# A change to a kernel

A Trainium2 kernel in Tile. Each change is traced through the code before it is run; then its result is given, and at the end why.

## The inputs

From the reference program:

~~~python
kernel_name = 'mk_cond_resid_d4_seqx_r4_9d0153'
~~~

The reference program's inputs, by name, type and shape:

~~~text
x: float32 [32, 64, 1024]
itok_B_78_3631: int32 [32]
itok_B_0_15: int32 [32]
itok_B_1_14: int32 [32]
itok_B_2_6: int32 [32]
L0_cond_log_dt: float32 [64]
L0_cond_C: float32 [64, 64, 2]
L0_cond_log_A_real: float32 [64, 64]
L0_cond_A_imag: float32 [64, 64]
L0_cond_D: float32 [64]
L1_cond_weight: float32 [16, 1024, 1024]
L2_cond_weight: float32 [16, 1024, 1024]
L3_cond_W_gate: float32 [2752, 1024]
L3_cond_W_up: float32 [2752, 1024]
L3_cond_W_down: float32 [1024, 2752]
L3_cond_A_gate: float32 [1, 16, 16, 1024]
L3_cond_B_gate: float32 [1, 16, 2752, 16]
L3_cond_A_up: float32 [1, 16, 16, 1024]
L3_cond_B_up: float32 [1, 16, 2752, 16]
L3_cond_A_down: float32 [1, 16, 16, 2752]
L3_cond_B_down: float32 [1, 16, 1024, 16]
~~~

## The kernel

This version passes the check below. Parts that the changes do not touch are left out, as marked.

~~~python
import math
from collections import deque
from contextlib import ExitStack
import concourse.bass as bass
import concourse.tile as tile
from concourse import mybir
from concourse._compat import with_exitstack
F32 = mybir.dt.float32
I32 = mybir.dt.int32
AF = mybir.ActivationFunctionType
ALU = mybir.AluOpType
PE = mybir.EngineType.PE
SP = mybir.EngineType.SP
DVE = mybir.EngineType.DVE
ACT = mybir.EngineType.Activation
POOL = mybir.EngineType.Pool
P = 128
B, H, L = 32, 64, 1024
NS = 64
KT = L // P
NCK = 4
BC = B // NCK
TC = BC * H
F = 2752
FM = F // (2 * P)
FH = FM * P
REST = P // 2
BLOCKS = ((0, 2), (2, 6), (6, FM))
MB = 4
MG = 2
NG = FM // MG
EARLY = 10
OWN_ENDS = 12
LATE = 5
ROTATING = 9
HA = 4
SEG = 2
TH = TC // 2
KH = KT // 2
TQ, KQ = TH // 2, KH // 2
QP = KQ * P
R = 16
S = 32
NE = 16
NP = H // 2
PAIRS = (2, 2, 4, 4, 4, 4, 4, 4, 4)
LQ = 32
NA = P // LQ
POWERS = (0, LQ, 2 * LQ, 3 * LQ, *range(1, LQ + 1), P)
NL = len(POWERS)
KROW = 2 * P
TWO_PI = 2.0 * math.pi
MAGIC = 1.5 * 2.0**23
# ... lines 54 to 58 left out
PI_IN = 3.1415925
CO_LVAL = 0
CO_SEL = CO_LVAL + NL
CO_HALF = CO_SEL + 2 * NA
CO_SIDE = CO_HALF + 1
CO_POS = CO_SIDE + 4
CO_R = CO_POS + KT
CO_OFF = CO_R + 1
CO_BM = CO_OFF + FM + 1
CO_N = CO_BM + 2 * H
# ... lines 69 to 95 left out
):
    nc = tc.nc
    cpool = ctx.enter_context(tc.tile_pool(name="cpool", bufs=1))
    xpool = ctx.enter_context(tc.tile_pool(name="xpool", bufs=2))
    wpool = ctx.enter_context(tc.tile_pool(name="wpool", bufs=ROTATING))
    psum = ctx.enter_context(
        tc.tile_pool(name="psum", bufs=8, space=bass.MemoryType.PSUM)
    )
    dpool = ctx.enter_context(
        tc.tile_pool(name="dpool", bufs=1, space=bass.MemoryType.DRAM)
    )
    def ps_tile(name):
        return psum.tile([P, 512], F32, tag="ps", name=name)
    cst = cpool.tile([P, CO_N], F32, tag="cst", name="cst")
    bmask = cst[:, CO_BM : CO_BM + 2 * H]
    def x_tile(c):
        return xpool.tile([P, KT, TC], F32, tag="x", name=f"x{c}")
# ... lines 113 to 116 left out
    epool = first.enter_context(tc.tile_pool(name="epool", bufs=1, side="right"))
    early = [epool.tile([P, L], F32, tag=f"e{i}", name=f"early{i}") for i in range(EARLY)]
# ... lines 119 to 122 left out
    cd = dpool.tile([NCK - 1, P, H // HA, HA * KT * BC], F32, tag="cd", name="cd")
    ids_sb = cpool.tile([1, 3 * B], I32, tag="ids", name="ids_sb")
    nc.sync.dma_start(ids_sb, ids)
    loads = []
    def layers(c):
        for b in range(c * BC, (c + 1) * BC + 1):
            if b < (c + 1) * BC:
                yield 0, b
            if b > c * BC:
                yield 1, b - 1
    def adapter_id(layer, b, last):
        with ExitStack() as after:
            if len(last) > 3 and last is loads:
                after.enter_context(tc.issue_after(last[-4]))
            return nc.values_load(
                ids_sb[0:1, layer * B + b : layer * B + b + 1],
                engines=[SP],
                min_val=0,
                max_val=NE - 1,
            )
    def load_weight(e, layer, b, kt, own):
        name = f"wa{layer}_{b}_{kt}"
        wt = early.pop(0) if own else wpool.tile([P, L], F32, tag="w", name=name)
        w = (w1, w2)[layer]
        load = nc.sync.dma_start(wt, w[bass.ds(e, 1), kt].rearrange("e p f -> p (e f)"))
        return wt, load.ins
    own = {3 * i + 2 for i in range(len(early) + LATE)}
    held = {}
    def first_weights():
        rotating = [k for k in range(3 * len(own)) if k not in own][:ROTATING]
        last, at_ = [], None
        for k in sorted([*own, *rotating]):
            layer, b = list(layers(0))[k // KT]
            if at_ != k // KT:
                at_, e = k // KT, adapter_id(layer, b, last)
                last.append(None)
            held[k], last[-1] = load_weight(e, layer, b, k % KT, k in own)
            yield
    def weights():
        k = 0
        for layer, b in (at_ for c in range(NCK) for at_ in layers(c)):
            e = None
            for kt in range(KT):
                if k in held:
                    yield held.pop(k)
                else:
                    if e is None:
# ... lines 170 to 175 left out
    before = first_weights()
    def fetch(n):
        for _ in range(n):
            next(before, None)
    def places():
        lpool = first.enter_context(tc.tile_pool(name="lpool", bufs=1, side="right"))
        for i in range(LATE):
            early.append(lpool.tile([P, L], F32, tag=f"l{i}", name=f"late{i}"))
    convolution(tc, cst, consts, xt, xf, ssm, eye, lens, xs[0], cd, ps_tile, fetch, places)
    for _ in before:
        pass
    came = {}
    later = deque()
    def fill(us):
        while later and later[0][0] <= us:
            cost, f = later.popleft()
            us -= cost
            f()
    def flush():
        while later:
            later.popleft()[1]()
    last_wr = []
    def bring(c):
# ... lines 199 to 202 left out
        for q in range(4):
            t = wpool.tile([P, n * HA, KT * BC], F32, tag="w", name=f"cv{c}_{q}")
# ... lines 205 to 210 left out
    def take(c):
        n, half = H // 4, KT * BC // 2
        for q in range(4):
            t = came.pop(q)
            for i in (0, 1):
                def add(q=q, t=t, i=i):
                    rows_ = slice(i * half, (i + 1) * half)
                    xv = xs[c].rearrange("p k (b h) -> p (k b) h", h=H)
                    xv = xv[:, rows_, q * n : (q + 1) * n]
                    nc.vector.tensor_add(xv, xv, t.rearrange("p i k -> p k i")[:, rows_])
                later.append((1.0, add))
    il = cpool.tile([P, 3 * NCK], I32, tag="il", name="il")
    nc.sync.dma_start(il, ids_lora)
    rowf = cpool.tile([P, 3 * NCK], F32, tag="rowf", name="rowf")
# ... lines 225 to 227 left out
    rows_half = cpool.tile([P, NCK, 2], I32, tag="rowh", name="rows_half")
    nc.vector.tensor_copy(rows_half.rearrange("p c t -> p (c t)"), rowf[:, NCK:])
    rows = cpool.tile([P, NCK, FM + 1], I32, tag="rows", name="rows")
# ... lines 231 to 238 left out
    ypool = [
        first.enter_context(tc.tile_pool(name="ypool", bufs=1, reuse_waits="tile"))
    ]
    def adapter(layer, b):
        c, lo = b // BC, (b % BC) * H
        acc = ps_tile(f"pa{layer}_{b}")
        for kt in range(KT):
            wt = next(stream)
            for s in range(2):
                for i in range(4):
                    nc.tensor.matmul(
                        acc[i * S : (i + 1) * S, s * 256 : (s + 1) * 256],
                        xs[c][:, kt, lo + s * S : lo + (s + 1) * S],
                        wt[:, i * 256 : (i + 1) * 256],
                        start=(kt == 0 and s == 0),
                        stop=(kt == KT - 1),
                        skip_group_check=True,
                    )
        y = ypool[0].tile([P, 512], F32, tag="t", name=f"y{layer}_{b}", bufs=1)
# ... lines 258 to 260 left out
    def adapters(c):
        for layer, b in layers(c):
            yield adapter(layer, b)
    def rest_tile(i, name):
        wt = wpool.tile([P, KT, P], F32, tag="w", name=f"wr{i}_{name}")
        load = nc.sync.dma_start(wt.rearrange("p k f -> p (k f)"), wr[i])
        return wt, load.ins
    def rest_part(c, wt, ps, t0, t1):
        tokens = slice(t0, t1)
        for kt in range(KT):
            nc.tensor.matmul(
                ps[:, tokens],
                wt[:, kt, :],
                xs[c][:, kt, tokens],
                start=(kt == 0),
                stop=(kt == KT - 1),
            )
# ... lines 278 to 282 left out
    hpool = ctx.enter_context(tc.tile_pool(name="hpool", bufs=1, reuse_waits="tile"))
    gpool = ctx.enter_context(tc.tile_pool(name="gpool", bufs=2, reuse_waits="tile"))
    ypool[0] = gpool
    def gather(t, table, at_):
        nc.gpsimd.indirect_dma_start(
            out=t,
            out_offset=None,
            in_=table,
            in_offset=bass.IndirectOffsetOnAxis(ap=at_, axis=0),
        )
    def b_rows(c, piece):
        t = gpool.tile([P, 4, P], F32, tag="bgu", name=f"bgu_{c}_{piece}", bufs=1)
        gather(t.rearrange("p g f -> p (g f)"), bgu, rows[:, c, piece : piece + 1])
        return t
    apool = ctx.enter_context(
        tc.tile_pool(name="apool", bufs=MB // MG, side="right", reuse_waits="tile")
# ... lines 299 to 301 left out
    qpool = [phase.enter_context(
        tc.tile_pool(name="qpool", bufs=1, side="right", reuse_waits="tile")
    )]
    sums = [dpool.tile([7, P, 4 * QP], F32, tag=f"sums{i}", name=f"sums{i}") for i in range(2 * NG)]
    parts = [dpool.tile([4, P, 3 * QP], F32, tag=f"parts{i}", name=f"parts{i}") for i in range(2 * NG)]
    cols = []
    def columns(table, c, n, name, tags=("raw", "at")):
        raw = gpool.tile([P, BC, n, R], F32, tag=tags[0], name=f"raw_{name}", bufs=1)
# ... lines 310 to 323 left out
        def in_order():
            t = gpool.tile([P, n, BC, R], F32, tag=tags[1], name=f"at_{name}", bufs=1)
            nc.scalar.copy(t, raw.rearrange("p b n r -> p n b r"))
            return t.rearrange("p n b r -> p n (b r)")
        return in_order
    FIRST, SECOND = slice(0, P // 2), slice(P // 2, P)
    tms = {}
    for name in "gu":
        tms[name] = hpool.tile([P, 2 * H], F32, tag=f"tm_{name}", name=f"tm_{name}")
    rest1 = hpool.tile([P, TC], F32, tag="rest1", name="rest1")
    rest2 = hpool.tile([P, 2, TH], F32, tag="rest2", name="rest2")
    def pair(j):
        return slice(2 * R * j, 2 * R * (j + 1))
    def low_rank(at, n, x_of, name):
        ps = ps_tile(f"pl_{name}")[:, : 2 * H]
# ... lines 339 to 349 left out
    def low_rank_down(at, acts, name, tv, last):
        v = gpool.tile([P, 2 * H], F32, tag="tv", name=f"tv_{name}", bufs=2)
        ps = low_rank(at, len(acts), lambda i: acts[i], name)
        nc.vector.tensor_mul(v, ps, bmask)
        if tv is not None:
            nc.vector.tensor_add(v, v, tv)
        if last:
            for j in range(BC // 2):
                t = rest2[pair(j % 2), j // 2, 2 * H * (j % 2) :][:, : 2 * H]
                nc.vector.tensor_copy(t, v[pair(j)])
        return v
    def expand(bt, name, groups):
# ... lines 362 to 373 left out
        lt = gpool.tile([P, 4, TC], F32, tag="lt", name=f"lt_{name}", bufs=1)
        def take_over():
            for j, ps in enumerate(banks):
                nc.scalar.copy(
                    lt[:, :n, 2 * H * j : 2 * H * (j + 1)],
                    ps[:, : n * 2 * H].rearrange("p (i t) -> p i t", i=n),
                )
        return lt, take_over
    def sides(a11, a12, a21, a22, s1, s2, s3, s4):
        nc.vector.tensor_add(s1, a21, a22)
        nc.vector.tensor_sub(s2, s1, a11)
        nc.vector.tensor_sub(s3, a11, a21)
        nc.vector.tensor_sub(s4, a12, s2)
        return a11, a12, s4, a22, s1, s2, s3
    def stationary(w, n, s):
        a11, a12, a21, a22 = (w[i][:, k, :n, :] for i in (0, 1) for k in (0, 1))
        s1, s2, s4 = (s[:, i, :n, :] for i in range(3))
        return sides(a11, a12, a21, a22, s1, s2, a21, s4)
    def moving(b11, b12, b21, b22, t1, t2, t3, t4):
        nc.vector.tensor_sub(t1, b12, b11)
        nc.vector.tensor_sub(t2, b22, t1)
        nc.vector.tensor_sub(t3, b22, b12)
        nc.vector.tensor_sub(t4, b21, t2)
        return b11, b21, b22, t4, t1, t2, t3
    def low_rank_of(c, gi, g):
        name = f"{c}_{gi}_{g}"
        lt, copy = expand(b_rows(c, 2 * gi + g), name, [("gu"[g], i) for i in range(4)])
        return lt.rearrange("p (i m) t -> p i m t", i=2), copy
    def halves_weight(gi, g, m, i, t):
        nc.sync.dma_start(t.rearrange("p k s f -> p (k s f)"), (wg, wu)[g][i, MG * gi + m])
        return t
    def halves_sums(gi, g, m, wt):
        st = qpool[0].tile([P, 3, KH, P], F32, tag=f"s{m}", name=f"s_{gi}_{g}_{m}")
        return wt, st, stationary(wt, KH, st)
    def halves_sides(gi, g, m):
        name = f"{gi}_{g}_{m}"
        wt = []
        for i in (0, 1):
            pool, tag, bufs = (wpool, "w", ROTATING) if i or m else (gpool, "wx", 1)
            t = pool.tile([P, 2, KH, P], F32, tag=tag, name=f"wf{i}_{name}", bufs=bufs)
            wt.append(halves_weight(gi, g, m, i, t))
        return halves_sums(gi, g, m, wt)
    def keep_sums(gi, g, q, wts, sts):
# ... lines 417 to 424 left out
        if n == 1:
            t = gpool.tile([P, 1, 4, KQ, P], F32, tag="t", name=name, bufs=1)
        else:
            t = qpool[0].tile([P, 2, 4, KQ, P], F32, tag="kept", name=name, bufs=2)
# ... lines 429 to 437 left out
    def halves(c, gi, g, o, xb, sides0, early, also=lambda: None):
# ... lines 439 to 443 left out
        def kept(q):
            if q or begun is None:
                kept_first.append(keep_sums(gi, g, q, wts, sts)())
        def kept_parts():
            d = parts[2 * gi + g]
            for lo, n, at_ in ((0, 1, [wts[m][1][:, 0:1] for m in range(MG)]), (1, 3, sts)):
                to = d[lo : lo + n].rearrange("j p e -> p j e")
                nc.gpsimd.dma_start(
                    to[:, :, : 2 * QP], at_[0][:, :n].rearrange("p j k f -> p j (k f)")
                )
                with tc.issue_after(kept_first[0]):
                    nc.gpsimd.dma_start(
                        to[:, :, 2 * QP :],
                        at_[1][:, :n, KQ:].rearrange("p j k f -> p j (k f)"),
                    )
        for m in range(MG):
            ws = sides_of[m]
            def product(ps, j, start):
                for kt in range(KH):
                    nc.tensor.matmul(
                        ps,
                        ws[j][:, kt, :],
                        xb[j][:, kt, :],
                        start=start and kt == 0,
                        stop=kt == KH - 1,
                        skip_group_check=True,
                    )
# ... lines 471 to 475 left out
            u, v = (
                gpool.tile([P, 2 * TQ], F32, tag=f"u{i}", name=f"u{i}_{name}_{m}", bufs=1)
# ... lines 478 to 520 left out
    def quarters(c, gi, g, o, xb, _, early, also=lambda: None):
# ... lines 522 to 526 left out
        def load(js):
            bs, as_ = [], []
            for j in js:
                t = wpool.tile([P, 3, KQ, P], F32, tag="w", name=f"wb{j}_{name}")
# ... lines 531 to 533 left out
            for j in js:
                if j == 0:
                    t = gpool.tile([P, 4, KQ, P], F32, tag="wx", name=f"wa{j}_{name}", bufs=1)
                else:
                    t = wpool.tile([P, 4, KQ, P], F32, tag="w", name=f"wa{j}_{name}")
# ... lines 539 to 546 left out
        def unit(js, mid, copies=None):
            n = len(js)
            ws = load(js)
            def product(ps, i, start):
                for w, j, to in zip(ws, js, range(n)):
                    for k in range(KQ):
                        nc.tensor.matmul(
                            ps[:, to * TQ : (to + 1) * TQ],
                            w[i][:, k, :],
                            xb[:, j, SLOT[i], k, :],
                            start=start and k == 0 and to == 0,
                            stop=k == KQ - 1,
                            skip_group_check=True,
                        )
# ... lines 561 to 563 left out
            t = gpool.tile([P, 4, 2 * TQ], F32, tag="t", name=f"t_{name}_{js_}", bufs=1)
            c11, c12, c21, c22 = (t[:, i, : n * TQ] for i in range(4))
            u, v = (
                gpool.tile([P, 2 * TQ], F32, tag=f"u{i}", name=f"u{i}_{name}_{js_}", bufs=1)[
# ... lines 568 to 600 left out
        def quarter(t):
            return [
                t[:, i, :, q * TH : (q + 1) * TH].rearrange("p m (q n) -> p m q n", q=2)
                for i in (0, 1)
                for q in (0, 1)
            ]
        add = nc.vector.tensor_add
# ... lines 608 to 617 left out
        def rows1():
            add(c12, c12, l12)
            add(o[:, 1], o[:, 1], lt[:, 1])
# ... lines 621 to 625 left out
    def act_tile(c, gi):
        return apool.tile([P, 2, MG, TC], F32, tag="act", name=f"act_{c}_{gi}")
    def gated(c, gi, xb, sides0, between, early):
# ... lines 629 to 632 left out
        def silu():
            for i in (0, 1):
                nc.scalar.activation(act[:, i], act[:, i], AF.Silu)
        up = gpool.tile([P, 2, MG, TC], F32, tag="cu", name=f"up_{c}_{gi}", bufs=1)
        sides0 = f(c, gi, 1, up, xb, sides0, early, silu)
        act_d = apool.tile([P, MG, 4, TH], F32, tag="actd", name=f"actd_{c}_{gi}")
        ab = []
        def times_up(i):
            nc.vector.tensor_mul(act[:, i], act[:, i], up[:, i])
        def moving_act(m):
            a = act[:, :, m]
            b11, b12, b21, b22 = (a[:, h, t * TH : (t + 1) * TH] for h in (0, 1) for t in (0, 1))
            t1, t2, t3, t4 = (act_d[:, m, j] for j in range(4))
            ab.append((b11, b21, b22, t4, t1, t2, t3))
            sub = nc.vector.tensor_sub
            later.append((0.85, lambda: (sub(t1, b12, b11), sub(t2, b22, t1))))
            later.append((0.85, lambda: (sub(t3, b22, b12), sub(t4, b21, t2))))
# ... lines 650 to 654 left out
    def rest(c):
        wts, pss = [], []
        t0 = 0 if c else TH
        def load():
            i = len(wts)
            wt, ins = rest_tile(i, c)
            last_wr[:] = [ins]
            wts.append(wt)
        def products():
            i = len(pss)
            ps = ps_tile(f"pr{i}_{c}")
            rest_part(c, wts[i], ps, t0, TC)
            pss.append(ps)
        def add_to(o, ps, a, begun):
            nc.vector.tensor_add(o[:, t0:], ps[:, t0:], a[:, t0:])
            if t0:
                nc.vector.tensor_add(o[:, :t0], begun, a[:, :t0])
# ... lines 672 to 687 left out
        lt, copy = expand(bt, f"{c}_rest", (("g", 0), ("u", 1), ("u", 2), ("g", 2)))
# ... lines 689 to 703 left out
    SLOT = (0, 2, 3, 6, 4, 5, 1)
    def prepare(c, name, at):
        x_c = xs[c]
        ps = low_rank(at, KT, lambda i: x_c[:, i, :], f"{name}_{c}")
        nc.vector.tensor_mul(tms[name], ps, bmask)
    def quarters_of(c):
        return [
            xs[c][:, k * KH : (k + 1) * KH, t * TH : (t + 1) * TH]
            for k in (0, 1)
            for t in (0, 1)
        ]
    def first_moving():
        xq = quarters_of(0)
        xd = qpool[0].tile([P, 7, KH, TH], F32, tag="xd", name="xd_0")
        for i, q in enumerate((0, 2)):
            nc.scalar.copy(xd[:, 4 + i], xq[q])
        def part(b0, b1):
            t = slice(b0 * H, b1 * H)
            nc.scalar.copy(xd[:, 6, :, t], xq[3][:, :, t])
            moving(*(q[:, :, t] for q in xq), *(xd[:, i, :, t] for i in range(4)))
        return [xd[:, i] for i in (4, 5, 6, 3, 0, 1, 2)], part
    def moving_of(c):
        xq = quarters_of(c)
        xd = qpool[0].tile([P, 7, 7, KQ, TQ], F32, tag="xd", name=f"xd_{c}")
        def q_of(k, t):
            q = xq[2 * k + t].rearrange("p (k s) (t n) -> p k t s n", k=2, t=2)
            return [q[:, i] for i in (0, 1)]
        def at_(j):
            return [xd[:, j, 2 * i : 2 * i + 2] for i in (0, 1)]
        def halves_of(i):
            b11, b12, b21, b22 = (q_of(k, t)[i] for k in (0, 1) for t in (0, 1))
            moving(b11, b12, b21, b22, *(at_(j)[i] for j in (4, 5, 6, 3)))
            for j, q in zip(range(3), (b11, b21, b22)):
                nc.scalar.copy(at_(j)[i], q)
# ... lines 738 to 749 left out
    def store():
        while kept_back:
            c, h = kept_back.pop()
            end = c == NCK - 1 and h == KH - 1
            nc.scalar.dma_start(out[c, h], xs[c][:, h, :])
            (nc.sync if end else nc.scalar).dma_start(out[c, h + KH], xs[c][:, h + KH, :])
    def ffn(c, xb, sides0, others):
        x_c = xs[c]
        more_come = c + 1 < NCK
        def other(us=0.0):
            if more_come:
                fill(us)
                next(others, None)
        def down_table(block):
            m0, m1 = BLOCKS[block]
            n = 2 * (m1 - m0) + (0 if block else 2)
            return columns(ad[:, block, :, :n], c, n, f"d{block}_{c}")
        raw = deque([down_table(0)])
        loaded = [1]
        def next_at():
            t = raw.popleft()()
            if loaded[0] < len(BLOCKS):
                raw.append(down_table(loaded[0]))
            elif more_come:
                raw.append(columns(ag, c + 1, KT, f"g_{c + 1}"))
            loaded[0] += 1
            return t
        def between(i):
            if i:
                other(5.0)
            else:
                store()
        left = rest(c)
# ... lines 783 to 785 left out
        for block, (m0, m1) in enumerate(BLOCKS):
# ... lines 787 to 789 left out
            def down_sides(done=False):
# ... lines 791 to 797 left out
                wt = wpool.tile([P, 2, 2, SEG, P], F32, tag="w", name=f"wd_{name}")
# ... lines 799 to 801 left out
                st = gpool.tile([P, 3, SEG, P], F32, tag="s", name=f"s_{name}")
                down[h, s0] = stationary([wt[:, 0], wt[:, 1]], SEG, st)
            acts, ab = [], []
            def tables(i):
                nonlocal at
                between(i)
                if i == 0:
                    at = next_at()
# ... lines 810 to 812 left out
                def early():
                    if end:
                        down_sides()
                    else:
                        fill(1.3 if c else 2.6)
# ... lines 818 to 837 left out
            if block == 0:
                wl = gpool.tile([P, KH, 3, P], F32, tag="cu", name=f"wm_{c}", bufs=1)
# ... lines 840 to 842 left out
            if c == 0 and last:
                phase.close()
                qpool[0] = ctx.enter_context(
                    tc.tile_pool(name="qpool1", bufs=1, side="right", reuse_waits="tile")
# ... lines 847 to 850 left out
            if last:
                wl = gpool.tile([P, 2, 2, L // 2], F32, tag="lt", name=f"wl_{c}", bufs=1)
# ... lines 853 to 859 left out
            for h in range(KH):
# ... lines 861 to 916 left out
                u = gpool.tile([P, 3, TH], F32, tag="t", name=f"uo_{name}", bufs=1)
# ... lines 918 to 947 left out
    tables = [columns(ag, 0, KT, "g_0"), columns(au, 0, KT, "u_0", ("cu", "lt"))]
    def begin_rest(i):
        wt, ps = rest_tile(i, "first")[0], ps_tile(f"pr{i}_first")
        rest_part(0, wt, ps, 0, TH)
        nc.scalar.copy((rest1, rest2[:, 0], rest2[:, 1])[i][:, :TH], ps[:, :TH])
        return wt
    places_ = act_tile(0, "first").rearrange("p i m t -> p i (m t)")
    other_ = apool.tile([P, MG, 4, TH], F32, tag="actd", name="actd_first")
    weight_places = [
        [
            gpool.tile([P, 2, KH, P], F32, tag="wx", name="wf0_first", bufs=1),
# ... lines 959 to 965 left out
    def first_weight(m, i):
        wfs[m][i] = halves_weight(0, 0, m, i, weight_places[m][i])
    acts0 = [act_tile(0, 0)]
    p1s = hpool.tile([P, MG, TH], F32, tag="p1s", name="p1s")
# ... lines 970 to 993 left out
    begin_products(0)
    ats = [in_order() for in_order in tables]
    next(layers0)
    part(2, 3)
# ... lines 998 to 1003 left out
    for m in range(MG):
        first_weight(m, 1)
    left0 = wr0, ps_tile("pr0_0")
    rest_part(0, *left0, TH, TH + TQ)
    part(3, 4)
# ... lines 1009 to 1014 left out
def convolution(tc, cst, consts, xt, xf, ssm, eye, lens, x0, cd, ps_tile, fetch, places):
    nc = tc.nc
    NG_ = len(PAIRS)
    with ExitStack() as ctx:
        ctx.enter_context(tc.manual_schedule(engines={DVE, ACT, POOL, SP}))
        g0 = ctx.enter_context(tc.tile_pool(name="g0", bufs=1))
        making = ExitStack()
        s1 = making.enter_context(tc.tile_pool(name="s1", bufs=1, side="right"))
        dram = ctx.enter_context(
            tc.tile_pool(name="kdram", bufs=1, space=bass.MemoryType.DRAM)
        )
        par = s1.tile([P, 6 * NP], F32, tag="par", name="par")
        nc.sync.dma_start(par, ssm)
        nc.sync.dma_start(cst, consts)
        units = [(g, u) for g, n in enumerate(PAIRS) for u in range(n // 2)]
        first_unit = [units.index((g, 0)) for g in range(NG_)]
        ufs, hks = {}, {}
        def load_u(g):
            for u in range(PAIRS[g] // 2):
                i = first_unit[g] + u
                ufs[i] = g0.tile([P, HA, NCK, KT * BC], F32, tag="uf", name=f"uf{i}", bufs=6)
                nc.sync.dma_start(ufs[i], xf[:, i * HA : (i + 1) * HA])
        load_u(0)
        signs = g0.tile([P, 2, P], F32, tag="eye", name="signs")
        nc.sync.dma_start(signs, eye)
        ln = g0.tile([P, B], I32, tag="len", name="ln")
        nc.sync.dma_start(ln, lens.partition_broadcast(P))
        load_u(1)
        nc.sync.dma_start(x0, xt[:, 0])
        aim, cre, cim = (par[:, i * NP : (i + 1) * NP] for i in range(2, 5))
        dskip = par[:, 5 * NP :]
        n_small = [0]
        def small():
            n_small[0] += 1
            return s1.tile([P, NP], F32, tag=f"sm{n_small[0]}", name=f"sm{n_small[0]}")
        def col(i):
            return cst[:, i : i + 1]
        def tt(o, a, b, op):
            nc.vector.tensor_tensor(o, a, b, op)
            return o
        def ts(o, a, c0, op0, c1=None, op1=None):
            if op1 is None:
                nc.vector.tensor_scalar(o, a, c0, None, op0)
            else:
                nc.vector.tensor_scalar(o, a, c0, c1, op0, op1)
            return o
        def stt(o, a, c, b, op0, op1):
            nc.vector.scalar_tensor_tensor(o, a, c, b, op0, op1)
            return o
        def reduced(theta, k):
            ts(k, theta, 1.0 / TWO_PI, ALU.mult, MAGIC, ALU.add)
            ts(k, k, MAGIC, ALU.subtract)
            for part in (C1, C2, C3):
                stt(theta, k, -part, theta, ALU.mult, ALU.add)
            return ts(theta, theta, PI_IN, ALU.min, -PI_IN, ALU.max)
        def cosine(o, r, k):
            nc.scalar.activation(k, r, AF.Abs)
            nc.scalar.activation(o, k, AF.Sin, scale=-1.0, bias=col(CO_HALF))
        def exponential(v):
            n = v.shape[1]
            def new(name, dtype=F32):
                return s1.tile([P, n], dtype, tag=f"ex{name}", name=f"ex{name}")
# ... lines 1077 to 1089 left out
        zt = s1.tile([P, 2, NP, NL], F32, tag="zt", name="zt")
        sz = s1.tile([P, 2, NP, NA], F32, tag="sz", name="sz")
        turn = g0.tile([P, 2, NP, 2], F32, tag="turn", name="turn")
        taps = s1.tile([P, 2, NP, 2, NA], F32, tag="taps", name="taps")
        N0 = sum(PAIRS[:3])
        def raised(q0, q1):
            rho = s1.tile([P, NP - N0, NL], F32, tag="rho", name=f"rho{q0}")[:, : q1 - q0]
            for o, v in ((zt[:, 1, q0:q1], y), (rho, x)):
                tt(
                    o,
                    v[:, q0:q1].unsqueeze(2).to_broadcast([P, q1 - q0, NL]),
                    cst[:, CO_LVAL : CO_LVAL + NL].unsqueeze(1).to_broadcast([P, q1 - q0, NL]),
                    ALU.mult,
                )
            return rho
        def turned(q0, q1):
            k, r = zt[:, 0, q0:q1], zt[:, 1, q0:q1]
            cosine(k, r, k)
            nc.scalar.activation(r, r, AF.Sin)
        def sized(q0, q1, rho):
            for i in range(2):
                tt(zt[:, i, q0:q1], zt[:, i, q0:q1], rho, ALU.mult)
        def tables(q0, q1):
            n = q1 - q0
            t = s1.tile([P, 2, NP - N0, NA], F32, tag="szt", name=f"szt{q0}")
            z = [zt[:, i, q0:q1, :NA] for i in range(2)]
            s = [v[:, q0:q1].unsqueeze(2).to_broadcast([P, n, NA]) for v in (s_re, s_im)]
            for i, (a, b, op) in enumerate(((0, 1, ALU.subtract), (1, 0, ALU.add))):
                tt(t[:, 0, :n], z[a], s[0], ALU.mult)
                tt(t[:, 1, :n], z[b], s[1], ALU.mult)
                tt(sz[:, i, q0:q1], t[:, 0, :n], t[:, 1, :n], op)
        def small_tables(q0, q1):
            n = q1 - q0
            for i in range(2):
                side = cst[:, CO_SIDE + 2 * i : CO_SIDE + 2 * i + 2]
                tt(
                    taps[:, i, q0:q1],
                    sz[:, i, q0:q1].unsqueeze(2).to_broadcast([P, n, 2, NA]),
                    side.unsqueeze(1).unsqueeze(3).to_broadcast([P, n, 2, NA]),
                    ALU.mult,
                )
            z = [zt[:, i, q0:q1, NL - 1] for i in range(2)]
            nc.vector.tensor_copy(turn[:, 0, q0:q1], z[0].unsqueeze(2).to_broadcast([P, n, 2]))
            nc.vector.tensor_copy(turn[:, 1, q0:q1, 1], z[1])
            ts(turn[:, 1, q0:q1, 0], z[1], -1.0, ALU.mult)
        x, y = small(), small()
        ex = exponential(par[:, 0 : 2 * NP])
        dt, ea = ex[:, :NP], ex[:, NP:]
        stt(x, ea, -1.0, dt, ALU.mult, ALU.mult)
        tt(y, aim, dt, ALU.mult)
        rho0 = raised(0, N0)
        t, em, ep, yh, u, sh, ch, w = (small() for _ in range(8))
        nc.scalar.activation(t, x, AF.Tanh, scale=0.5)
        nc.scalar.activation(rho0, rho0, AF.Exp)
        ts(yh, y, 0.5, ALU.mult)
        reduced(yh, u)
        reduced(zt[:, 1, :N0], zt[:, 0, :N0])
        nc.scalar.activation(sh, yh, AF.Sin)
        cosine(ch, yh, w)
        turned(0, N0)
        ts(em, t, -1.0, ALU.mult, 1.0, ALU.add)
        nc.vector.reciprocal(em, em)
# ... lines 1152 to 1184 left out
        nc.scalar.activation(m0, r2, AF.Sqrt)
        sized(0, N0, rho0)
        acr, neg, sg = w, t, em
        stt(acr, cr, -1.0, cr, ALU.mult, ALU.max)
# ... lines 1189 to 1208 left out
        tt(s_im, q, sg, ALU.add)
        tables(0, N0)
        kps = dram.tile([H, KROW], F32, tag="kp", name="kp")
        zero = g0.tile([P, 2, max(PAIRS), 2, B], F32, tag="t", name="zero")
# ... lines 1213 to 1215 left out
        lnf = g0.tile([P, B], F32, tag="lnf", name="lnf")
        mask = g0.tile([P, NCK, KT, BC], F32, tag="mask", name="mask")
        maskf = mask.rearrange("p c k b -> p (c k b)")
        nc.gpsimd.tensor_copy(lnf, ln)
        powers = {}
        def new_powers(g, u):
            i = first_unit[g] + u
            m = s1.tile([P, 2, 2, 2, NA, LQ], F32, tag="m", name=f"m{i}")
            zs = g0.tile([P, 2, 2, P + 1], F32, tag="zs", name=f"zs{i}", bufs=6)
            powers[i] = zs
            q = sum(PAIRS[:g]) + 2 * u
            def add():
                nc.gpsimd.tensor_copy(zs[:, :, :, 0], sz[:, :, q : q + 2, 0])
                m_ = m.rearrange("p c j i a b -> p c j i (a b)")
                tt(zs[:, 0, :, 1:], m_[:, 0, :, 0], m_[:, 1, :, 1], ALU.subtract)
                tt(zs[:, 1, :, 1:], m_[:, 0, :, 1], m_[:, 1, :, 0], ALU.add)
            return m, q, add
        def products(g, u):
            m, q, add = new_powers(g, u)
            for j in range(2):
                for a in range(NA):
                    for c in range(2):
                        nc.scalar.activation(
                            m[:, c, j, :, a],
                            zt[:, :, q + j, NA : NA + LQ],
                            AF.Copy,
                            scale=sz[:, c, q + j, a : a + 1],
                        )
            return add
        def products_now(g, u):
            m, q, add = new_powers(g, u)
            for j in range(2):
                for c in range(2):
                    tt(
                        m[:, c, j],
                        zt[:, :, q + j, NA : NA + LQ].unsqueeze(2).to_broadcast([P, 2, NA, LQ]),
                        sz[:, c, q + j].unsqueeze(1).unsqueeze(3).to_broadcast([P, 2, NA, LQ]),
                        ALU.mult,
                    )
            add()
        states = {}
        def inputs(g):
            n, q0, i0 = PAIRS[g], sum(PAIRS[:g]), first_unit[g]
            ps = ps_tile(f"pk{g}")[: 2 * NA, : n * LQ].rearrange("a (q b) -> a q b", b=LQ)
            for j in range(n):
                for i in range(2):
                    nc.tensor.matmul(
                        ps[:, j],
                        taps[:, i, q0 + j].rearrange("p s a -> p (s a)"),
                        powers[i0 + j // 2][:, i, j % 2, :LQ],
                        start=(j == 0 and i == 0),
                        stop=False,
                        skip_group_check=True,
                    )
            nc.tensor.matmul(
                ps[:, :, 0],
                cst[:, CO_SEL : CO_SEL + 2 * NA],
                dskip[:, q0 : q0 + n],
                start=False,
                stop=True,
                skip_group_check=True,
            )
            ks = g0.tile([2 * NA, max(PAIRS), LQ], F32, tag="ks", name=f"ks{g}")[:, :n]
            nc.scalar.copy(ks, ps)
            kp = kps[2 * q0 : 2 * (q0 + n), P:].rearrange("(q s) (a b) -> s a q b", s=2, b=LQ)
            for s in range(2):
                nc.scalar.dma_start(kp[s], ks[s * NA : (s + 1) * NA])
            es = []
            for u in range(n // 2):
                zs = powers[i0 + u]
                ps = ps_tile(f"pt{i0 + u}").rearrange("p (j i t) -> p j i t", j=2, i=2)
                for j in range(2):
                    for i in range(2):
                        nc.tensor.matmul(
                            ps[:, j, i],
                            zs[:, i, j, :P],
                            signs[:, i],
                            start=(i == 0 and j == 0),
                            stop=True,
                            skip_group_check=True,
                        )
                e = g0.tile([P, 2, 2, P], F32, tag="e", name=f"e{i0 + u}", bufs=2)
                nc.scalar.copy(e, ps)
                es.append(e)
            xg = g0.tile([P, KT - 1, max(PAIRS), 2, B], F32, tag="xg", name=f"xg{g}", bufs=2)
            xg = xg[:, :, :n]
            states[g] = xg
            nv = (KT - 1) * B
            for j in range(n):
                ps = ps_tile(f"pv{q0 + j}")
                uf = ufs[i0 + j // 2]
                for i in range(2):
                    for side in range(2):
                        half = slice(side * NS, (side + 1) * NS)
                        nc.tensor.matmul(
                            ps[half, i * nv : (i + 1) * nv],
                            es[j // 2][:, j % 2, i, half],
                            uf[:, 2 * (j % 2) + side, :, : (KT - 1) * BC],
                            start=(i == 0),
                            stop=True,
                            skip_group_check=True,
                        )
                nc.scalar.copy(
                    xg[:, :, j].rearrange("p k i (c b) -> p (i c) k b", b=BC),
                    ps[:, : 2 * nv].rearrange("p (i k b) -> p i k b", k=KT - 1, b=BC),
                )
        def load_taps(g):
            for u in range(PAIRS[g] // 2):
                i = first_unit[g] + u
                hks[i] = g0.tile([P, HA, P], F32, tag="hk", name=f"hk{i}", bufs=3)
                nc.sync.dma_start(
                    hks[i],
                    bass.AP(
                        tensor=kps.tensor,
                        offset=kps[i * HA : i * HA + 1, 1:2].offset,
                        ap=[[1, P], [KROW, HA], [1, P]],
                    ),
                )
        def swapped(v):
            ap = [list(d) for d in v.ap]
            offset = v.offset + ap[-2][0]
            ap[-2][0] = -ap[-2][0]
            return bass.AP(tensor=v.tensor, offset=offset, ap=ap)
        def scan(g):
            n = PAIRS[g]
            xg = states[g]
            q0 = sum(PAIRS[:g])
            w = turn[:, :, q0 : q0 + n].rearrange("p c q i -> p c (q i)")
            w = w.unsqueeze(3).to_broadcast([P, 2, 2 * n, B])
            for k in range(1, KT - 1):
                t = g0.tile([P, 2, max(PAIRS), 2, B], F32, tag="t", name=f"t{g}_{k}")[:, :, :n]
# ... lines 1347 to 1356 left out
        def outputs(g):
            out = []
            for u in range(PAIRS[g] // 2):
                i_ = first_unit[g] + u
                banks = [ps_tile(f"py{i_}_{s}").rearrange("p (j t) -> p j t", j=2) for s in range(2)]
                uf, hk, zs, xg = ufs.pop(i_), hks.pop(i_), powers.pop(i_), states[g]
                for j in range(2):
                    for side in range(2):
                        nc.tensor.matmul(
                            banks[side][:, j],
                            hk[:, 2 * j + side],
                            uf[:, 2 * j + side].rearrange("p c e -> p (c e)"),
                            start=(j == 0),
                            stop=False,
                            skip_group_check=True,
                        )
                for j in range(2):
                    for i in range(2):
                        for side in range(2):
                            half = slice(side * NS, (side + 1) * NS)
                            nc.tensor.matmul(
                                banks[side][:, j].rearrange(
                                    "p (c k b) -> p c k b", c=NCK, b=BC
                                )[:, :, 1:],
                                zs[half, i, j, 1:],
                                xg[half, :, 2 * u + j, i].rearrange(
                                    "p k (c b) -> p c k b", b=BC
                                ),
                                start=False,
                                stop=(i == 1),
                                skip_group_check=True,
                            )
                out.append((i_, banks))
            return out
        def taken(i_, banks):
            ha = i_ * HA
            tmp = g0.tile([P, NCK, 2, 2, KT * BC], F32, tag="tmp", name=f"tmp{i_}", bufs=2)
            for side in range(2):
                tt(
                    tmp[:, :, :, side].rearrange("p c j e -> p j c e"),
                    banks[side].rearrange("p j (c e) -> p j c e", c=NCK),
                    maskf.rearrange("p (c e) -> p c e", c=NCK)
                    .unsqueeze(1)
                    .to_broadcast([P, 2, NCK, KT * BC]),
                    ALU.mult,
                )
            xv = x0.rearrange("p k (b h) -> p k b h", h=H)[:, :, :, ha : ha + HA]
            tv = tmp[:, 0].rearrange("p j s (k b) -> p k b (j s)", b=BC)
            tt(xv, xv, tv, ALU.add)
            nc.sync.dma_start(
                cd.rearrange("c p g e -> p c g e")[:, :, i_],
                tmp[:, 1:].rearrange("p c j s e -> p c (j s e)"),
            )
        def after(g, todo):
            steps = scan(g) if 0 <= g < NG_ else iter(())
            for i, _ in enumerate(steps):
                for f in todo.pop(i, ()):
                    f()
            for i in sorted(todo):
                for f in todo[i]:
                    f()
        load_u(2)
        fetch(10)
        products_now(0, 0)
        add1 = products(1, 0)
        small_tables(0, N0)
        rho1 = raised(N0, NP)
        inputs(0)
        load_taps(0)
        add1()
        reduced(zt[:, 1, N0:], zt[:, 0, N0:])
        nc.vector.tensor_tensor(
            mask,
            lnf.rearrange("p (c b) -> p c b", c=NCK).unsqueeze(2).to_broadcast([P, NCK, KT, BC]),
            cst[:, CO_POS : CO_POS + KT].unsqueeze(1).unsqueeze(3).to_broadcast([P, NCK, KT, BC]),
            ALU.is_gt,
        )
        add20 = products(2, 0)
        inputs(1)
        load_taps(1)
        fetch(2)
        nc.scalar.activation(rho1, rho1, AF.Exp)
        turned(N0, NP)
        add21 = products(2, 1)
        after(0, {2: [add20], 5: [add21]})
        for it in range(NG_):
            done = outputs(it)
            if it + 3 == NG_:
                making.close()
                places()
            more = it + 3 < NG_
            todo = {1: [lambda: taken(*done[0])]}
            if len(done) > 1:
                todo[3] = [lambda: taken(*done[1])]
            if more and it:
                adds = [products(it + 3, u) for u in range(PAIRS[it + 3] // 2)]
            if it + 2 < NG_:
                inputs(it + 2)
            if more and not it:
                todo[2] = [lambda: sized(N0, NP, rho1), lambda: tables(N0, NP)]
                todo[4] = [lambda: small_tables(N0, NP)]
                after(1, todo)
                for u in range(PAIRS[3] // 2):
                    products(3, u)()
            elif more:
                for u, add in enumerate(adds):
                    todo.setdefault((2, 5)[u], []).append(add)
            if more:
                load_u(it + 3)
            if it or not more:
                after(it + 1, todo)
            if it + 2 < NG_:
                load_taps(it + 2)
            fetch(2 if it < 3 else 0 if it + 3 < NG_ else 99)
def _constants(np):
    p = np.arange(P)
    c = np.zeros((P, CO_N), np.float32)
    c[:, CO_LVAL : CO_LVAL + NL] = POWERS
    c[0, CO_SEL] = c[1, CO_SEL + NA] = 1.0
    c[:, CO_HALF] = 0.5 * np.pi
    side = p[:, None] // NS == np.arange(2)
# ... lines 1478 to 1483 left out
def _layouts(np, v):
# ... lines 1485 to 1488 left out
    def states(a):
        return a.reshape(NP, 2, NS).transpose(1, 2, 0).reshape(P, NP)
    c = v["L0_cond_C"]
    ssm = np.concatenate(
        [
# ... lines 1494 to 1497 left out
            states(c[..., 1]),
            np.concatenate([v["L0_cond_D"].reshape(NP, 2).T, np.zeros((P - 2, NP), np.float32)]),
        ],
        axis=1,
    )
    eye = np.stack([np.eye(P), -np.eye(P)], axis=1).astype(np.float32)
    def adapters(w):
        w = w.reshape(NE, KT, 4, S, KT, P)
        return w.transpose(0, 4, 5, 2, 1, 3).reshape(NE, KT, P, L)
    def halves(w, axis):
        w = np.moveaxis(w, axis, 0)
        return w[: 2 * FH].reshape(2, FM, P, -1), w[2 * FH :]
    def hidden(w):
        w, left = halves(w, 0)
        w = w.reshape(2, FM, P, KT, P).transpose(0, 1, 4, 3, 2).reshape(2, FM, P, L)
        left = left.reshape(-1, KT, P).transpose(2, 1, 0)
        return w, left[:, :, :P], left[:, :, P:]
# ... lines 1515 to 1517 left out
    def quarters(w):
        w = w.reshape(2, NG, MG, P, 2, 2, QP)
        w = np.stack([w[0, :, :, :, 0], w[0, :, :, :, 1], w[1, :, :, :, 1]], axis=1)
        return np.concatenate([w[:, :, 0, :, 0], w[:, :, 0, :, 1], w[:, :, 1, :, 1]], axis=3)
    wq = np.stack([quarters(wg), quarters(wu)], axis=1).reshape(2 * NG, 3, P, 3 * QP)
    wd, left = halves(v["L3_cond_W_down"], 1)
# ... lines 1524 to 1526 left out
    def a_columns(a):
        return a[0].reshape(NE, R, KT, P).transpose(0, 3, 2, 1)
    ag, au = a_columns(v["L3_cond_A_gate"]), a_columns(v["L3_cond_A_up"])
    a, left = halves(v["L3_cond_A_down"][0].reshape(NE * R, F), 1)
    a = a.reshape(2, FM, P, NE, R).transpose(3, 2, 0, 1, 4)
    ad = np.zeros((NE, len(BLOCKS), P, 2 * MB, R), np.float32)
    for i, (m0, m1) in enumerate(BLOCKS):
        n = 2 * (m1 - m0)
        ad[:, i, :, :n] = a[:, :, :, m0:m1].reshape(NE, P, n, R)
    left = left.reshape(P + REST, NE, R).transpose(1, 0, 2)
# ... lines 1537 to 1539 left out
    def b_rows(b):
        b, left = halves(b[0].transpose(1, 0, 2).reshape(F, NE * R), 0)
        b = b.reshape(2, NG, MG, P, NE * R).transpose(1, 4, 0, 2, 3)
        return b.reshape(NG, NE * R, 2 * MG, P), left.T
# ... lines 1544 to 1579 left out
def kernel(**inputs):
    import numpy as np
    import concourse.bacc as bacc
    from concourse.bass_utils import run_bass_kernel_spmd
    arrays = _layouts(np, {k: np.asarray(a) for k, a in inputs.items()})
    nc = bacc.Bacc("TRN2", target_bir_lowering=False, num_devices=1)
    args = [
        nc.dram_tensor(
# ... lines 1588 to 1591 left out
    out = nc.dram_tensor("out_y", (NCK, KT, P, TC), F32, kind="ExternalOutput").ap()
# ... lines 1593 to 1601 left out
~~~

## The check

Each version is built for the chip and then run in the instruction-level simulator with its race detector on. The run must end, and the outputs must be finite and agree with the reference within bounds. A version can fail by a data race, a semaphore race, a deadlock, NaN or inf, wrong values, a read of memory that it has not written, or a refusal by the build. The simulator fills memory that was never written with NaN and refuses most reads of bytes that still belong to an earlier tile. Tile gives a tile its slot at its first write; tiles of one tag take their slots in the order in which the code first writes them, while other ready work may be reordered; a deadlock over slots is found when the kernel is built. The race detector takes semaphore waits and drains, with what follows from them, as order. Queue order serves between TensorE's matmuls and transposes, except in the row-tile case below; on another engine it does not order a compute instruction's write after an earlier compute instruction's read, whatever the distance. It also counts as data races, when nothing orders them, two engines on one PSUM bank and 32-partition quadrant, reads included; two matmuls from different row tiles of one tiling mode into one bank and quadrant; and two Pool instructions in which different Q7 cores both read or both write the same 16 partitions, the cores being counted from each operand's start partition. A wait on an engine's compute instruction covers its earlier compute instructions. Most reads of SBUF or PSUM bytes last written under another tensor's name are refused, padding included.

## Change 1, to the kernel above

~~~diff
--- before.py
+++ after.py
@@ -29,9 +29,9 @@
 MB = 4
 MG = 2
 NG = FM // MG
-EARLY = 10
+EARLY = 9
 OWN_ENDS = 12
-LATE = 5
+LATE = 7
 ROTATING = 9
 HA = 4
 SEG = 2
@@ -1220,7 +1220,7 @@
         powers = {}
         def new_powers(g, u):
             i = first_unit[g] + u
-            m = s1.tile([P, 2, 2, 2, NA, LQ], F32, tag="m", name=f"m{i}")
+            m = s1.tile([P, 2, 2, 2, NA, LQ], F32, tag="m", name=f"m{i}", bufs=2)
             zs = g0.tile([P, 2, 2, P + 1], F32, tag="zs", name=f"zs{i}", bufs=6)
             powers[i] = zs
             q = sum(PAIRS[:g]) + 2 * u
@@ -1256,6 +1256,23 @@
         states = {}
         def inputs(g):
             n, q0, i0 = PAIRS[g], sum(PAIRS[:g]), first_unit[g]
+            es = []
+            for u in range(n // 2):
+                zs = powers[i0 + u]
+                ps = ps_tile(f"pt{i0 + u}").rearrange("p (j i t) -> p j i t", j=2, i=2)
+                for j in range(2):
+                    for i in range(2):
+                        nc.tensor.matmul(
+                            ps[:, j, i],
+                            zs[:, i, j, :P],
+                            signs[:, i],
+                            start=(i == 0 and j == 0),
+                            stop=True,
+                            skip_group_check=True,
+                        )
+                e = g0.tile([P, 2, 2, P], F32, tag="e", name=f"e{i0 + u}", bufs=2)
+                nc.scalar.copy(e, ps)
+                es.append(e)
             ps = ps_tile(f"pk{g}")[: 2 * NA, : n * LQ].rearrange("a (q b) -> a q b", b=LQ)
             for j in range(n):
                 for i in range(2):
@@ -1280,23 +1297,6 @@
             kp = kps[2 * q0 : 2 * (q0 + n), P:].rearrange("(q s) (a b) -> s a q b", s=2, b=LQ)
             for s in range(2):
                 nc.scalar.dma_start(kp[s], ks[s * NA : (s + 1) * NA])
-            es = []
-            for u in range(n // 2):
-                zs = powers[i0 + u]
-                ps = ps_tile(f"pt{i0 + u}").rearrange("p (j i t) -> p j i t", j=2, i=2)
-                for j in range(2):
-                    for i in range(2):
-                        nc.tensor.matmul(
-                            ps[:, j, i],
-                            zs[:, i, j, :P],
-                            signs[:, i],
-                            start=(i == 0 and j == 0),
-                            stop=True,
-                            skip_group_check=True,
-                        )
-                e = g0.tile([P, 2, 2, P], F32, tag="e", name=f"e{i0 + u}", bufs=2)
-                nc.scalar.copy(e, ps)
-                es.append(e)
             xg = g0.tile([P, KT - 1, max(PAIRS), 2, B], F32, tag="xg", name=f"xg{g}", bufs=2)
             xg = xg[:, :, :n]
             states[g] = xg
@@ -1418,12 +1418,12 @@
         load_u(2)
         fetch(10)
         products_now(0, 0)
-        add1 = products(1, 0)
+        adds = [products(1, 0)]
         small_tables(0, N0)
         rho1 = raised(N0, NP)
         inputs(0)
         load_taps(0)
-        add1()
+        adds.pop()()
         reduced(zt[:, 1, N0:], zt[:, 0, N0:])
         nc.vector.tensor_tensor(
             mask,
@@ -1431,40 +1431,45 @@
             cst[:, CO_POS : CO_POS + KT].unsqueeze(1).unsqueeze(3).to_broadcast([P, NCK, KT, BC]),
             ALU.is_gt,
         )
-        add20 = products(2, 0)
+        adds = [products(2, 0)]
         inputs(1)
         load_taps(1)
         fetch(2)
         nc.scalar.activation(rho1, rho1, AF.Exp)
         turned(N0, NP)
-        add21 = products(2, 1)
-        after(0, {2: [add20], 5: [add21]})
+        adds.append(products(2, 1))
+        after(0, {2: [adds.pop(0)]})
         for it in range(NG_):
             done = outputs(it)
             if it + 3 == NG_:
                 making.close()
                 places()
             more = it + 3 < NG_
-            todo = {1: [lambda: taken(*done[0])]}
+            todo = {i: [] for i in range(1, 6)}
+            todo[1 if it < 2 else 2] += [lambda: taken(*done[0])]
             if len(done) > 1:
-                todo[3] = [lambda: taken(*done[1])]
-            if more and it:
-                adds = [products(it + 3, u) for u in range(PAIRS[it + 3] // 2)]
+                todo[4] += [lambda: taken(*done[1])]
+            last = 3
+            if it == 0:
+                todo[2] += [lambda: sized(N0, NP, rho1)]
+                todo[3] += [lambda: tables(N0, NP)]
+                todo[4] += [adds.pop()]
+                todo[5] += [lambda: small_tables(N0, NP)]
+                last = 5
+            elif adds:
+                last = 5 if it == 1 else 3
+                todo[2 if it == 1 else 1] += [adds.pop(0)]
+                todo[last] += [adds.pop(0)]
             if it + 2 < NG_:
-                inputs(it + 2)
-            if more and not it:
-                todo[2] = [lambda: sized(N0, NP, rho1), lambda: tables(N0, NP)]
-                todo[4] = [lambda: small_tables(N0, NP)]
-                after(1, todo)
-                for u in range(PAIRS[3] // 2):
-                    products(3, u)()
-            elif more:
-                for u, add in enumerate(adds):
-                    todo.setdefault((2, 5)[u], []).append(add)
+                todo[last] += [lambda: inputs(it + 2)]
             if more:
                 load_u(it + 3)
-            if it or not more:
-                after(it + 1, todo)
+                todo[last] += [
+                    lambda: adds.extend(
+                        products(it + 3, u) for u in range(PAIRS[it + 3] // 2)
+                    )
+                ]
+            after(it + 1, todo)
             if it + 2 < NG_:
                 load_taps(it + 2)
             fetch(2 if it < 3 else 0 if it + 3 < NG_ else 99)
~~~

### Trace

1. Hunks in order.
 - `EARLY` 10→9 and `LATE` 5→7: pools `epool` and `lpool`, set `own`, list `early`.
 - Tag `m` gets `bufs=2` in `s1`.
 - In `inputs`, the `pt` transposes and their `e` copies (tags `ps`, `e`) move ahead of the `pk` group.
 - The start code keeps the add closures in the list `adds`; add21 leaves the `after(0)` call.
 - In the loop, `todo` is pre-filled; `inputs(it + 2)` and `products(it + 3, u)` run as callbacks inside `after(it + 1)`; `load_u(3)` moves earlier. Tags involved include `ps`, `e`, `ks`, `zs`, `xg`, `uf`, `hk`, `m`, `tmp`.

2. Does `early.pop(0)` ever meet an empty list? `own` has 9+4+7=20 keys, 2, 5, ..., 59, the 4 being the views of `place` in `early`. `rotating` is 0,1,3,4,6,7,9,10,12. The sorted list is 0..12 (13 keys, 4 own), then 14,17,20,...,59 (16 own), 29 in all. Fetches before `places()` are 10, 2, and 2 for each of it=0,1,2, then zeros: 18 keys. These end at k=26 and hold 4+5=9 own keys, exactly `EARLY`. `places()` appends 7 tiles behind the 4 views of `place`, and `fetch(99)` at it=6 takes the last eleven keys, 29..59. The count closes with none spare. The last key gives 59//8=7, the same adapter index as the old last key 56.

3. Space. One `m` is 2·2·2·4·32·4 = 4096 bytes, so `s1` grows by 4096 and `epool` shrinks by 4096; the right side's peak during making is unchanged. Later `epool`+`lpool` is 16·4096=65536 against 61440. The printed part of `s1` is par 768, zt 9472, sz 1024, taps 2048, rho 3552, szt 768 and two `m` 8192, making 25824, plus small tiles and `ex` tiles partly left out. `lpool` at 28672 thus nearly fits inside the old `s1` room, and `g0` leaves with the convolution. Growth is small; the full total cannot be formed.

4. `m` slots. `products_now(0,0)` and `products(1,0)` take two slots, and the first is consumed by its immediate `add()`. `products(2,0)` is issued after `adds.pop()()`, and `products(2,1)` then takes the slot of m(1,0), whose add has been issued. At it=0, `todo[4]` runs add21, then step 5 issues two products for group 3. Is a product ever issued ahead of the add that frees its slot? At it=1 adds run at 2 and 5, and products for group 4 come last in `todo[5]`; at it=2..5 adds run at 1 and 3, and products come last in `todo[3]`. Two slots always suffice, and ACT never waits on a DVE instruction placed behind it.

5. Python closures. Every callback runs inside `after` of the same iteration, so `it` and `done` hold the intended values. `adds.pop(0)` is evaluated while `todo` is built: two entries exist at it=1..6. At it=5 the extend makes products(8); at it=6 both are popped; at it=7,8 the list is empty and nothing is popped. At it=8, `scan` is replaced by `iter(())` and the sorted sweep runs both `taken` calls. The yields of `scan` are left out, but any number is safe: leftovers run in ascending key order.

6. Are table values ready? At it=0: `sized` at 2, `tables(N0, NP)` at 3, add21 at 4, `small_tables` at 5, then `inputs(2)`, then products(3). N0=2+2+4=8. Group 2 uses q 4..7, whose `taps` came from `small_tables(0, N0)`. Products(3) reads `zt` and `sz` at q≥8 after steps 2 and 3. `inputs(3)` at it=1 reads `taps` from 8 on, written at it=0. `scan(1)` reads `turn` q 2..3 while `small_tables` writes q≥8, so the bytes are disjoint. `scan(3)` first runs at it=2.

7. Powers before readers. `inputs(2)` needs units 2 and 3: add20 ran in `after(0)`, add21 at step 4. For it=1..6 both adds precede `inputs(it+2)` in list order. `outputs(it+1)` comes an iteration later. `zs` has 6 buffers: at add time groups it+1 and it+2 hold at most 4, fewer than before.

8. Moved `pt` block. `ps[:, j, i]` sets start only at i=j=0, in its own bank; later quarter columns find cleared bits and overwrite, which the Trainium skill's PSUM page states for disjoint columns. The `pk` group begins afterwards in another tile. `e` with 2 buffers: both copies precede the `pv` matmuls reading them, and the next group's copies wait only on earlier PE work. Does `pk` read anything `pt` changes? No.

9. PSUM slots. `outputs` holds 4 banks; `inputs` takes pt×2, pk, pv×4. At it≥2, `taken(*done[1])` is at step 4, after `inputs` at 3. If a `pv` needs such a bank, ACT's copy waits for DVE's step 4, and DVE there waits on ACT only for earlier `inputs` or products. No cycle. Evacuation by ACT and DVE touches different tiles, hence different banks.

10. `xg`, 2 buffers: `inputs(it+2)` takes the slot of group it, read last by `outputs(it)`, already issued; `scan(it+1)` works on the other slot. `uf`, 6 buffers: after `outputs(0)` pops one, groups 1,2,3 hold 1+2+2=5; at it=1 groups 2,3,4 hold 6. `load_u` on SP waits only on `outputs(it)`, needing no later SP work. `hk`, 3 buffers: the fourth waits on `outputs(it+1)`; the `taken` DMAs precede it on SP, so nothing it waits for sits behind it. `load_taps(it+2)` follows `inputs(it+2)` and its `kp` DMAs, so Tile sees the DRAM write before the read.

11. At it=6 `making.close()` and `places()` come before the new adds and `inputs(8)`. Could late weights overwrite `m`, `sz`, `taps` or `par` too soon? All first writes of `s1` tiles, products(8) included, happen by it=5. The late tiles are first written by `fetch(99)` at the end of it=6, after the adds at 1 and 3 and `inputs(8)` in code. Tile's release of a tile depends on all its accessors, so those DMAs wait. The old code already read `taps` and `dskip` after the close; what is new is `m` and `sz`. The waited-for DVE, Pool and PE work needs no SP instruction behind that fetch. The order holds if releases count accessors traced after the close.

12. New operands: Pool copies `sz` SBUF to SBUF as before; no engine or shape changes. Elementwise values are unchanged; only issue order moves.

13. Weighing: no fault found. The riskiest new access is the read of `m` after `making.close()`, closed by `fetch(...)` standing after `after(it + 1, todo)` together with releases covering all accessors. Next is the exact count of nine early tiles, closed by the 18 fetches. Left-out uses of `OWN_ENDS`, `scan` and the small tiles leave some doubt. The forecast is a pass.

Verdict before the run: it passes the check (chance of passing: 79 in 100).

### Result

The version passed the check. It also gave the right result on a Trainium2 chip.

## Why change 1 passed

A near version was refused by the build:

~~~text
ValueError: Not enough space for pool "s1" with 28.71875 kb per partition, max_allocated=0 in MemoryType.SB. There was 24.90625 kb per partition left
  Pool allocated at kernel.py:1022
  line 1595, in kernel: kernel_body(tc, *args, out)
~~~

From that version to this one:

~~~diff
--- before.py
+++ after.py
@@ -30,7 +30,7 @@
 MG = 2
 NG = FM // MG
-EARLY = 10
+EARLY = 9
 OWN_ENDS = 12
-LATE = 5
+LATE = 7
 ROTATING = 9
 HA = 4
@@ -1446,8 +1446,9 @@
                 places()
             more = it + 3 < NG_
-            todo = {1: [], 2: [], 3: [], 4: [], 5: []}
+            todo = {i: [] for i in range(1, 6)}
             todo[1 if it < 2 else 2] += [lambda: taken(*done[0])]
             if len(done) > 1:
                 todo[4] += [lambda: taken(*done[1])]
+            last = 3
             if it == 0:
                 todo[2] += [lambda: sized(N0, NP, rho1)]
@@ -1455,16 +1456,19 @@
                 todo[4] += [adds.pop()]
                 todo[5] += [lambda: small_tables(N0, NP)]
+                last = 5
             elif adds:
+                last = 5 if it == 1 else 3
                 todo[2 if it == 1 else 1] += [adds.pop(0)]
-                todo[5 if it == 1 else 3] += [adds.pop(0)]
+                todo[last] += [adds.pop(0)]
             if it + 2 < NG_:
-                inputs(it + 2)
-            if more and it:
+                todo[last] += [lambda: inputs(it + 2)]
+            if more:
                 load_u(it + 3)
-                adds = [products(it + 3, u) for u in range(PAIRS[it + 3] // 2)]
+                todo[last] += [
+                    lambda: adds.extend(
+                        products(it + 3, u) for u in range(PAIRS[it + 3] // 2)
+                    )
+                ]
             after(it + 1, todo)
-            if more and not it:
-                load_u(it + 3)
-                adds = [products(it + 3, u) for u in range(PAIRS[it + 3] // 2)]
             if it + 2 < NG_:
                 load_taps(it + 2)
~~~

The tightest place is the space for `s1`. The added `bufs=2` on tag `m` puts a second tile of 2·2·2·4·32·4 = 4096 bytes into it. The near version has the same `s1` demand but still has `EARLY = 10`. Its message gives 28.71875 KiB wanted and 24.90625 KiB left, a shortfall of 3.8125 KiB (3904 bytes).

Each `early` tile is 1024·4 = 4096 bytes, and `epool` is open while `s1` is made. `EARLY = 9` therefore leaves 28.90625 KiB, and `s1` fits with 192 bytes to spare.

The rule that decides is the builder's, from the message: a pool must fit in what is left when it is allocated.

The lost tile costs nothing. Before `places()`, 10+2+2+2+2 = 18 keys are fetched, and 9 of them are in `own`. `LATE = 7` then serves the last seven, in 28 KiB against the 28.71875 KiB that `making.close()` frees.

The near version also runs `inputs(it + 2)` and the products outside the callbacks. Its build stopped at space, so that order was not run. In this version each callback list puts the adds before `inputs` and the new products last, so two `m` slots suffice.

The trace in hindsight. The forecast was right, and step 3 decided it: `s1` gains 4096 bytes and `epool` gives up 4096. Step 2 showed that nine early tiles are enough. One phrase in step 3 is false: `lpool` "nearly fits inside the old `s1` room". The old room is 28.71875 − 4 = 24.71875 KiB (25312 bytes), 3360 bytes too small. The new one is 29408 bytes and holds the 28672 with 736 over. Step 3 left its total open because the small and `ex` tiles are left out; the message now supplies it. Step 5 did not depend on the unseen yields of `scan`, since `after` runs leftover callbacks in key order. Step 11 rested on releases covering accessors traced after the close; the pass shows no fault from it in the simulator. Step 13 ranked that read first and did not name space, which had only 192 bytes spare.

To carry over. When a change adds a buffer to one pool, find which pool open at the same time gives up the same bytes, then count the fetches made before the replacement tiles arrive to see that the smaller pool still suffices.
